# A change to a kernel

A Trainium2 kernel in Tile for eight cores. Each change is traced through the code before it is run; then its result is given, and at the end why.

## The inputs

From the reference program:

~~~python
kernel_name = 'mk_flamingo_gated_d1_seqx_r8_df9345'
~~~

The reference program's inputs, by name, type and shape, before any split over the cores:

~~~text
x: bfloat16 [8, 256, 128]
ctx_1024: bfloat16 [8, 256, 128]
g_xattn: bfloat16 [1]
g_ffn: bfloat16 [1]
L0_xattn_Wq: bfloat16 [128, 128]
L0_xattn_bq: bfloat16 [128]
L0_xattn_Wk: bfloat16 [128, 128]
L0_xattn_bk: bfloat16 [128]
L0_xattn_Wv: bfloat16 [128, 128]
L0_xattn_bv: bfloat16 [128]
L0_xattn_Er: bfloat16 [256, 8]
L0_ffn_gate_w: bfloat16 [15, 128]
L0_ffn_fc1_w: bfloat16 [15, 256, 128]
L0_ffn_fc1_b: bfloat16 [15, 256]
L0_ffn_geglu_mult: bfloat16 [15, 128]
L0_ffn_fc2_w: bfloat16 [15, 128, 128]
L0_ffn_fc2_b: bfloat16 [15, 128]
L0_ffn_s_fc1_w: bfloat16 [512, 128]
L0_ffn_s_fc1_b: bfloat16 [512]
L0_ffn_s_geglu_mult: bfloat16 [256]
L0_ffn_s_fc2_w: bfloat16 [128, 256]
L0_ffn_s_fc2_b: bfloat16 [128]
~~~

## The kernel

This version passes the check below.

~~~python
import concourse.bass as bass
from concourse import mybir
BF = mybir.dt.bfloat16
F32 = mybir.dt.float32
U32 = mybir.dt.uint32
ACT = mybir.ActivationFunctionType
ALU = mybir.AluOpType
AX = mybir.AxisListType
C0 = 4
IPW = 140
BIG = -1.0e30
SCALE = 8.0 ** -0.5
ALL8 = ("core_a", "core_b", "hbm")
def input_shard_spec():
    return {
        "x": (ALL8, None, None),
        "ctx_1024": (ALL8, None, None),
        "L0_ffn_s_fc1_w": (ALL8, None),
        "L0_ffn_s_fc1_b": (ALL8,),
        "L0_ffn_fc2_w": (None, ALL8, None),
        "L0_ffn_s_fc2_w": (ALL8, None),
    }
def kernel(tc, ins, outs):
    nc = tc.nc
    ET = mybir.EngineType
    with (
        tc.sbuf_pool(name="sb", bufs=1) as sb,
        tc.sbuf_pool(name="wk", bufs=3) as wk,
        tc.psum_pool(name="ps", bufs=2) as ps,
        tc.manual_schedule(engines={ET.PE, ET.Activation, ET.DVE, ET.Pool, ET.SP}),
    ):
        _body(nc, tc, ins, outs[0], sb, wk, ps)
def _body(nc, tc, ins, out, sb, wk, ps):
    def T(shape, name, dt=BF):
        return sb.tile(shape, dt, name=name)
    def mtile(shape, dt, name):
        return ps.tile(shape, dt, name=name, tag="m")
    x_sb = T([128, 2, 128], "x_sb")
    ctx_sb = T([128, 2, 128], "ctx_sb")
    ipad = T([128, IPW], "ipad")
    wqkv = T([128, 3, 128], "wqkv")
    wq2 = T([128, 128], "wq2")
    bk = T([128, 1], "bk")
    er = T([128, 2, 8], "er")
    m4 = T([128, 4], "m4")
    m16 = T([128, 16], "m16")
    mask1t = T([128, 16, 32], "mask1")
    ErS = T([128, 3, 384], "ErS")
    gx = T([128, 2], "gx")
    bv_bc = T([128, 128], "bv_bc")
    w1n = T([128, 4, 128], "w1n")
    wsn = T([64, 128], "wsn")
    w2n = T([120, 2, 128], "w2n")
    w2sn = T([16, 2, 128], "w2sn")
    slA = T([128, 64], "slA")
    slB = T([128, 784], "slB")
    GA = T([128, 8, 64], "GA")
    GB = T([128, 8, 784], "GB")
    mu = T([17, 128], "mu")
    gwn = T([16, 128], "gwn")
    fb = T([128, 128], "fb")
    wz = T([128, 256], "wz")
    eps = T([128, 1], "eps", F32)
    xh = T([128, 2, 128], "xh")
    erz = T([128, 2, 544], "erz")
    xT = T([128, 264], "xT")
    V1 = T([128, 2, 16, 9], "V1")
    xh2 = T([128, 2, 128], "xh2")
    comb = T([128, 2, 128], "comb")
    W1 = [T([128, 16, 32], f"W1_{i}") for i in range(8)]
    W2 = [T([128, 16, 11, 4], f"W2_{i}") for i in range(2)]
    PTa = T([128, 16, 256], "PTa")
    PTb = T([128, 16, 128], "PTb")
    qT = T([128, 256], "qT")
    kT = T([128, 256], "kT")
    cT = T([128, 256], "cT")
    wT = T([128, 3, 128], "wT")
    wqR = T([128, 16, 4, 8], "wqR")
    x1 = T([128, 2, 128], "x1", F32)
    xb = T([128, 2, 128], "xb", F32)
    nc.scalar.preload_act_table_set("natural_log_exp_and_others")
    nc.sync.dma_start(x_sb[:], ins["x"][0].rearrange("(p b) d -> p b d", b=2))
    nc.scalar.dma_start(er[:], ins["L0_xattn_Er"][:, :].rearrange("(b p) d -> p b d", p=128))
    nc.sync.dma_start(wqkv[:, 0, :], ins["L0_xattn_Wq"][:, :])
    with nc.allow_non_contiguous_dma(reason="bias columns"):
        nc.scalar.dma_start(wq2[:, 127:128], ins["L0_xattn_bq"][:].rearrange("(p o) -> p o", o=1))
    nc.sync.dma_start(ctx_sb[:], ins["ctx_1024"][0].rearrange("(p b) d -> p b d", b=2))
    nc.scalar.dma_start(wqkv[:, 1, :], ins["L0_xattn_Wk"][:, :])
    nc.sync.dma_start(wqkv[:, 2, :], ins["L0_xattn_Wv"][:, :])
    with nc.allow_non_contiguous_dma(reason="bias columns"):
        nc.sync.dma_start(bk[:], ins["L0_xattn_bk"][:].rearrange("(p o) -> p o", o=1))
    nc.sync.dma_start(wsn[:], ins["L0_ffn_s_fc1_w"][:, :])
    nc.sync.dma_start(w2n[:], ins["L0_ffn_fc2_w"][:, :, :].rearrange("e d f -> (e d) f").rearrange("(k p) f -> p k f", p=120))
    blk = (nc.sync.partition_id() * 15) // 4
    nc.sync.dma_start(w1n[:], ins["L0_ffn_fc1_w"][:, :, :].rearrange("e f d -> (e f) d")[bass.ds(blk * 128, 512), :]
                      .rearrange("(j p) d -> p j d", p=128))
    nc.sync.dma_start(slB[127:128, 0:512],
                      ins["L0_ffn_fc1_b"][:, :].rearrange("(o e) f -> o (e f)", o=1)[:, bass.ds(blk * 128, 512)])
    nc.sync.dma_start(w2sn[:], ins["L0_ffn_s_fc2_w"][:, :].rearrange("d (u f) -> d u f", u=2))
    nc.sync.dma_start(slA[127:128, :], ins["L0_ffn_s_fc1_b"][:].rearrange("(o f) -> o f", o=1))
    nc.sync.dma_start(mu[0:2, :], ins["L0_ffn_s_geglu_mult"][:].rearrange("(t p) -> t p", p=128))
    nc.sync.dma_start(mu[2:17, :], ins["L0_ffn_geglu_mult"][:, :])
    nc.sync.dma_start(gwn[0:15, :], ins["L0_ffn_gate_w"][:, :])
    nc.sync.dma_start(gx[:, 0:1], ins["g_xattn"][:].partition_broadcast(128))
    nc.sync.dma_start(gx[:, 1:2], ins["g_ffn"][:].partition_broadcast(128))
    nc.sync.dma_start(bv_bc[:], ins["L0_xattn_bv"][:].partition_broadcast(128))
    def zero(eng, ap):
        eng.memset(ap.bitcast(U32), 0)
    ident = ipad[:, C0:C0 + 128]
    mask1 = mask1t[:]
    zero(nc.vector, wz[:])
    zero(nc.vector, erz[:].rearrange("p a b -> p (a b)"))
    nc.vector.memset(eps[:], 1e-5)
    nc.vector.memset(xh[:, :, 127:128], 1.0)
    zero(nc.vector, xT[:, 256:264])
    zero(nc.gpsimd, ipad[:])
    nc.gpsimd.affine_select(out=ipad[:], in_=ipad[:], pattern=[[-1, IPW]], compare_op=ALU.not_equal, fill=1.0,
                            base=C0, channel_multiplier=1)
    with nc.allow_low_precision("sums of zeros and one 1"):
        nc.vector.tensor_reduce(m4[:], ident.rearrange("p (s i d) -> p i s d", s=4, i=4), AX.XY, ALU.add)
        nc.vector.tensor_reduce(m16[:], ident.rearrange("p (h d) -> p h d", d=8), AX.X, ALU.add)
    nc.vector.tensor_copy(mask1, m16[:].unsqueeze(2).to_broadcast([128, 16, 32]))
    zero(nc.gpsimd, ErS[:].rearrange("p a b -> p (a b)"))
    nc.gpsimd.affine_select(out=ErS[96:128, :, 256:384], in_=ErS[96:128, :, 256:384], pattern=[[0, 3], [-1, 128]],
                            compare_op=ALU.is_ge, fill=BIG, base=-1, channel_multiplier=1)
    for f in range(2):
        nc.gpsimd.tensor_copy(W2[f][96:128], ident[96:128, 96:100].unsqueeze(1).unsqueeze(1).to_broadcast([32, 16, 11, 4]))
    nc.gpsimd.memset(V1[:, :, :, 8:9], 1.0)
    bk32 = T([128, 1], "bk32", F32)
    nc.gpsimd.tensor_copy(bk32[:], bk[:])
    nc.gpsimd.memset(xh2[:, :, 127:128], 1.0)
    zero(nc.gpsimd, comb[:].rearrange("p a b -> p (a b)"))
    nc.gpsimd.memset(comb[:, :, 15:16], 1.0)
    zero(nc.gpsimd, fb[:])
    nc.gpsimd.dma_start(fb[0:15, :], ins["L0_ffn_fc2_b"][:, :])
    nc.gpsimd.dma_start(fb[15:16, :], ins["L0_ffn_s_fc2_b"][:].rearrange("(o d) -> o d", o=1))
    gws = T([16, 128], "gws")
    nc.gpsimd.tensor_tensor(gws[0:15, :], gwn[0:15, :], gwn[0:15, 127:128].to_broadcast([15, 128]), ALU.subtract)
    S0 = ps.tile([128, 2, 512], F32, name="S0", tag="S")
    def spin(n):
        for _ in range(n):
            nc.tensor.matmul(S0[:, 1, 0:256], wz[:, 0:128], wz[:], start=True, stop=True)
    spin(12)
    def stats(src):
        mv = wk.tile([128, 2, 2], F32, name="mv")
        st = wk.tile([128, 2, 6], F32, name="st")
        for b in range(2):
            nc.vector.bn_stats(st[:, b, :], src[:, b, :])
        for b in range(2):
            nc.vector.bn_aggr(mv[:, b, :], st[:, b, :])
        rs = wk.tile([128, 2], F32, name="rs")
        nc.scalar.activation(rs[:], mv[:, :, 1], ACT.Ln, bias=eps[:])
        nc.scalar.activation(rs[:], rs[:], ACT.Exp, scale=-0.5)
        return mv, rs
    def normed(src, dst, mv, rs):
        for b in range(2):
            nc.vector.tensor_scalar(dst[:, b, 0:127], src[:, b, 0:127], mv[:, b, 0:1], rs[:, b:b + 1],
                                    ALU.subtract, ALU.mult)
    mv1, rs1 = stats(x_sb)
    for b in range(2):
        nc.vector.tensor_copy(
            erz[:, b, :].rearrange("p (i c) -> p i c", c=136)[:, :, 0:128].rearrange(
                "p i (s e) -> p i s e", e=32)[:, :, 0:3, 0:8],
            er[:, b, :].unsqueeze(1).unsqueeze(1).to_broadcast([128, 4, 3, 8]))
    def e_mm(b):
        for i in range(4):
            nc.tensor.matmul(S0[:, 0, 128 * b:128 * b + 132], erz[:, b, 128 * i:128 * i + 128],
                             ipad[:, C0 - i:C0 - i + 132], start=(b == 0 and i == 0), stop=(b == 1 and i == 3),
                             skip_group_check=True)
    e_mm(0)
    nc.vector.tensor_scalar(wq2[:, 0:127], wqkv[:, 0, 0:127], wqkv[:, 0, 127:128], None, ALU.subtract)
    tq = mtile([128, 128], BF, "tq")
    nc.tensor.transpose(tq[:], wq2[:], ident)
    e_mm(1)
    normed(x_sb, xh, mv1, rs1)
    nc.scalar.copy(wT[:, 0, :], tq[:])
    nc.scalar.copy(wqR[:], tq[:].rearrange("p (h d) -> p h d", d=8).unsqueeze(2).to_broadcast([128, 16, 4, 8]))
    t1 = mtile([128, 2, 128], BF, "t1")
    for b in range(2):
        nc.tensor.transpose(t1[:, b, :], xh[:, b, :], ident)
    nc.vector.tensor_copy(xT[:, 0:256].rearrange("d (p b) -> d b p", b=2), t1[:])
    tkc = ps.tile([128, 2, 1024], BF, name="tkc", tag="S")
    for i in range(2):
        nc.tensor.transpose(tkc[:, 0, 128 * i:128 * i + 128], ctx_sb[:, i, :], ident)
    nc.vector.tensor_copy(cT[:].rearrange("d (p b) -> d b p", b=2), tkc[:, 0, 0:256].rearrange("d (b p) -> d b p", b=2))
    nc.tensor.transpose(tkc[:, 1, 0:128], wqkv[:, 1, :], ident)
    nc.scalar.copy(wT[:, 1, :], tkc[:, 1, 0:128])
    spin(1)
    for s in range(3):
        nc.scalar.copy(ErS[32 * s:32 * s + 32, s, 0:260], S0[32 * s:32 * s + 32, 0, 0:260])
    q_ps = mtile([128, 256], F32, "q_ps")
    nc.tensor.matmul(q_ps[:], wT[:, 0, :], xT[:, 0:256], start=True, stop=True)
    nc.vector.tensor_copy(qT[:], q_ps[:])
    def rp_mm(f, hb):
        xv = xT[:, 132 * f:132 * f + 132].rearrange("p (k s i) -> p k s i", s=3, i=4)
        rp = ps.tile([128, 8, 11, 4], F32, name="rp", tag="r")
        for h in range(8):
            for s in range(3):
                nc.tensor.matmul(rp[32 * s:32 * s + 32, h, :, :],
                                 wqR[:, 8 * hb + h, :, :].rearrange("p a b -> p (a b)"),
                                 xv[:, :, s, :], start=True, stop=True)
        return rp
    def build_w2(f, hb, rp):
        nc.vector.tensor_tensor(
            W2[f][0:96, 8 * hb:8 * hb + 8, :, :], rp[0:96],
            m4[0:96].unsqueeze(1).unsqueeze(1).to_broadcast([96, 8, 11, 4]), ALU.mult)
    def build_w1(ic):
        nc.vector.tensor_tensor(
            W1[ic][:], qT[:, 32 * ic:32 * ic + 32].unsqueeze(1).to_broadcast([128, 16, 32]), mask1, ALU.mult)
    build_w1(0)
    rp = rp_mm(0, 0)
    build_w2(0, 0, rp)
    k_ps = mtile([128, 256], F32, "k_ps")
    nc.tensor.matmul(k_ps[:], wT[:, 1, :], cT[:], start=True, stop=True)
    nc.scalar.activation(kT[:], k_ps[:], ACT.Identity, bias=bk32[:])
    build_w1(1)
    rp = rp_mm(0, 1)
    build_w2(0, 1, rp)
    rp10 = rp_mm(1, 0)
    tv = mtile([128, 128], BF, "tv")
    nc.tensor.transpose(tv[:], wqkv[:, 2, :], ident)
    nc.scalar.copy(wT[:, 2, :], tv[:])
    v_ps = mtile([128, 2, 128], F32, "v_ps")
    for b in range(2):
        nc.tensor.matmul(v_ps[:, b, :], cT[:, 128 * b:128 * b + 128], wT[:, 2, :], start=True, stop=True)
    nc.scalar.copy(V1[:, :, :, 0:8], v_ps[:].rearrange("p b (h d) -> p b h d", d=8))
    def score_bank(S, ic, jb):
        nc.tensor.matmul(S, kT[:, 128 * jb:128 * jb + 128], W1[ic][:], start=True, stop=False,
                         skip_group_check=True)
        for gi in range(8):
            g = 8 * ic + gi
            s, slot = g % 3, g // 3
            c0 = 255 - 4 * g + 128 * jb
            nc.tensor.matmul(S[:, :, 4 * gi:4 * gi + 4], ErS[:, s, c0:c0 + 128],
                             W2[slot // 11][:, :, slot % 11, :], start=False,
                             stop=(gi == 7), skip_group_check=True)
    def scores(icp, jb):
        S = ps.tile([128, 2, 16, 32], F32, name="S", tag="S")
        for u in range(2):
            score_bank(S[:, u, :, :], 2 * icp + u, jb)
        pt, i0 = (PTa, 64 * icp) if jb == 0 else (PTb, 64 * icp - 128)
        nc.scalar.activation(
            pt[:, :, i0:i0 + 64].rearrange("p h (u i) -> p u h i", u=2), S[:], ACT.Exp, scale=SCALE)
    scores(0, 0)
    build_w1(2)
    build_w1(3)
    rp11 = rp_mm(1, 1)
    scores(1, 0)
    build_w2(1, 0, rp10)
    build_w2(1, 1, rp11)
    build_w1(4)
    build_w1(5)
    build_w1(6)
    build_w1(7)
    w1s = T([128, 4, 128], "w1s")
    wss = T([64, 128], "wss")
    nc.vector.tensor_tensor(w1s[:], w1n[:], w1n[:, :, 127:128].to_broadcast([128, 4, 128]), ALU.subtract)
    nc.vector.tensor_tensor(wss[:], wsn[:], wsn[:, 127:128].to_broadcast([64, 128]), ALU.subtract)
    scores(2, 0)
    muT = T([128, 17], "muT")
    gT = T([128, 16], "gT")
    tm = mtile([128, 64], BF, "tm")
    tw = mtile([128, 864], BF, "tw")
    nc.tensor.transpose(tm[:, 0:17], mu[:], ident[0:17, 0:17])
    nc.tensor.transpose(tm[:, 32:47], gws[0:15, :], ident[0:15, 0:15])
    for j in range(4):
        nc.tensor.transpose(tw[:, 128 * j:128 * j + 128], w1s[:, j, :], ident)
    nc.tensor.transpose(tw[:, 784:848], wss[:], ident[0:64, 0:64])
    for u in range(2):
        nc.tensor.transpose(tw[:, 512 + 16 * u:528 + 16 * u], w2sn[:, u, :], ident[0:16, 0:16])
        nc.tensor.transpose(tw[:, 544 + 120 * u:664 + 120 * u], w2n[:, u, :], ident[0:120, 0:120])
    nc.vector.tensor_copy(muT[:], tm[:, 0:17])
    nc.vector.tensor_copy(gT[:, 0:15], tm[:, 32:47])
    nc.vector.tensor_copy(slA[0:127, :], tw[0:127, 784:848])
    nc.vector.tensor_copy(slB[0:127, 0:512], tw[0:127, 0:512])
    nc.vector.tensor_tensor(slB[:, 512:784].rearrange("p (u d) -> p u d", d=16),
                            tw[:, 512:784].rearrange("p (u d) -> p u d", d=16),
                            muT[:].unsqueeze(2).to_broadcast([128, 17, 16]), ALU.mult)
    with tc.collective(replica_groups=[list(range(8))], shared_outs=[GA[:], GB[:]], sems=1) as cc:
        (recv,) = cc.sems
        inc = cc.remote_dma_broadcast_einops(GA[:], slA[:], remote_sem=recv, repeat="R p f -> S p R f")
        inc += cc.remote_dma_broadcast_einops(GB[:], slB[:], remote_sem=recv, repeat="R p f -> S p R f")
        cc.wait_inc(recv, inc, acquire=[GA[:], GB[:]])
    scores(3, 0)
    tg = T([128, 2], "tg", F32)
    ta = T([128, 2], "ta", F32)
    tb = T([128, 2], "tb", F32)
    tsg = T([128, 2], "tsg", F32)
    nc.scalar.activation(ta[:], gx[:], ACT.Abs)
    nc.scalar.activation(tsg[:], gx[:], ACT.Sign)
    nc.scalar.activation(ta[:], ta[:], ACT.Exp, scale=-2.0)
    nc.vector.tensor_scalar(tb[:], ta[:], 1.0, None, ALU.add)
    nc.vector.reciprocal(tb[:], tb[:])
    nc.vector.tensor_scalar(ta[:], ta[:], -1.0, 1.0, ALU.mult, ALU.add)
    nc.vector.tensor_tensor(ta[:], ta[:], tb[:], ALU.mult)
    nc.vector.tensor_tensor(tg[:], ta[:], tsg[:], ALU.mult)
    nc.vector.scalar_tensor_tensor(
        xb[:], bv_bc[:].unsqueeze(1).to_broadcast([128, 2, 128]), tg[:, 0:1], x_sb[:], ALU.mult, ALU.add)
    scores(2, 1)
    scores(3, 1)
    def w1T(u, t):
        if u < 2:
            return GA[:].rearrange("p r f -> p (r f)")[:, 256 * t + 128 * u:256 * t + 128 * u + 128]
        k = 2 * (u - 2) + t
        r = max(r for r in range(8) if r * 15 // 4 <= k)
        j = k - r * 15 // 4
        return GB[:, r, 128 * j:128 * j + 128]
    def w2T(u):
        return GB[:, :, 512 + 16 * u:528 + 16 * u]
    def spin2(n):
        wp = ps.tile([128, 512], F32, name="wp", tag="r")
        for _ in range(n):
            nc.tensor.matmul(wp[:, 0:256], wz[:, 0:128], wz[:], start=True, stop=True)
    def weighted_values():
        O = mtile([128, 2, 16, 9], F32, "O")
        for b in range(2):
            for h in range(16):
                nc.tensor.matmul(O[:, b, h, :], PTa[:, h, :].rearrange("j (p b) -> j b p", b=2)[:, b, :],
                                 V1[:, 0, h, :], start=(b == 0 and h == 0), stop=False, skip_group_check=True)
        for b in range(2):
            for h in range(16):
                nc.tensor.matmul(O[64:128, b, h, :], PTb[:, h, :].rearrange("j (p b) -> j b p", b=2)[:, b, :],
                                 V1[:, 1, h, :], start=False, stop=True, skip_group_check=True)
        rec = wk.tile([128, 2, 16], F32, name="rec")
        nc.vector.reciprocal(rec[:], O[:, :, :, 8])
        at = wk.tile([128, 2, 16, 8], F32, name="at")
        nc.vector.scalar_tensor_tensor(
            at[:], O[:, :, :, 0:8], tg[:, 0:1],
            rec[:].unsqueeze(3).to_broadcast([128, 2, 16, 8]), ALU.mult, ALU.mult)
        nc.vector.tensor_tensor(x1[:], at[:].rearrange("p b h d -> p b (h d)"), xb[:], ALU.add)
    x2T = T([128, 256], "x2T")
    combT = T([128, 256], "combT")
    mine = T([128, 2, 128], "mine")
    def moe():
        spin2(20)
        mv, rs = stats(x1)
        normed(x1, xh2, mv, rs)
        t3 = mtile([128, 256], BF, "t3")
        for b in range(2):
            nc.tensor.transpose(t3[:, 128 * b:128 * b + 128], xh2[:, b, :], ident)
        nc.vector.tensor_copy(x2T[:], t3[:])
        groups = [(0, 1)] + [(2 + 2 * i, 3 + 2 * i) for i in range(7)] + [(16,)]
        XG, GE, XC, A, BB = {}, {}, {}, {}, {}
        def pe_xg(k):
            S = ps.tile([128, 2, 2, 256], F32, name="XG", tag="S")
            for t in (1, 0):
                for i, u in enumerate(groups[k]):
                    nc.tensor.matmul(S[:, 1 - t, i, :], w1T(u, t), x2T[:], start=True, stop=True)
            XG[k] = S
        def act_gelu(k):
            n = len(groups[k])
            GE[k] = wk.tile([128, 2, 256], BF, name="ge")
            nc.scalar.activation(GE[k][:, 0:n, :], XG[k][:, 0, 0:n, :], ACT.Gelu)
        def pe_b(k):
            B = ps.tile([128, 4, 256], BF, name="B", tag="r")
            e0 = groups[k][0] - 2
            for e in range(e0, min(15, e0 + 4)):
                for b in range(2):
                    nc.tensor.transpose(B[:, e - e0, 128 * b:128 * b + 128],
                                        comb[:, b, e:e + 1].to_broadcast([128, 128]), ident)
            BB[k], BB[k + 1] = B[:, 0:2, :], B[:, 2:4, :]
        def dve_t(k):
            n = len(groups[k])
            XC[k] = wk.tile([128, 2, 256], BF, name="xc")
            nc.vector.tensor_tensor(XC[k][:, 0:n, :], XG[k][:, 1, 0:n, :], GE[k][:, 0:n, :], ALU.mult)
            if k == 0:
                A[k] = XC[k]
        def dve_a(k):
            n = len(groups[k])
            A[k] = wk.tile([128, 2, 256], BF, name="a")
            nc.vector.tensor_tensor(A[k][:, 0:n, :], XC[k][:, 0:n, :], BB[k][:, 0:n, :], ALU.mult)
        def pe_y(k):
            for i, u in enumerate(groups[k]):
                for b in range(2):
                    nc.tensor.matmul(y[:, b, :], A[k][:, i, 128 * b:128 * b + 128], w2T(u),
                                     start=(k == 0 and i == 0 and b == 0), stop=(k == 8), skip_group_check=True)
        spin2(2)
        lg = mtile([128, 2, 16], F32, "lg")
        for b in range(2):
            nc.tensor.matmul(lg[:, b, 0:15], x2T[:, 128 * b:128 * b + 128], gT[:, 0:15], start=True, stop=True)
        mx = wk.tile([128, 2, 8], F32, name="mx")
        nmx = wk.tile([128, 2], F32, name="nmx")
        ex = wk.tile([128, 2, 15], F32, name="ex")
        em = wk.tile([128, 2, 15], F32, name="em")
        sa = wk.tile([128, 2], F32, name="sa")
        st3 = wk.tile([128, 2], F32, name="st3")
        for b in range(2):
            nc.vector.max(mx[:, b, :], lg[:, b, 0:15])
        nc.vector.tensor_scalar(nmx[:], mx[:, :, 0], -1.0, None, ALU.mult)
        for b in range(2):
            nc.scalar.activation(ex[:, b, :], lg[:, b, 0:15], ACT.Exp, bias=nmx[:, b:b + 1],
                                 accum_out=sa[:, b:b + 1])
        nc.scalar.preload_act_table_set("gelu_and_others")
        pe_xg(0)
        pe_xg(1)
        for b in range(2):
            nc.vector.scalar_tensor_tensor(em[:, b, :], lg[:, b, 0:15], mx[:, b, 2:3], ex[:, b, :],
                                           ALU.is_ge, ALU.mult, accum_out=st3[:, b:b + 1])
        nc.vector.scalar_tensor_tensor(st3[:], sa[:], 1e-20, st3[:], ALU.mult, ALU.add)
        nc.vector.reciprocal(st3[:], st3[:])
        nc.vector.tensor_tensor(comb[:, :, 0:15], em[:], st3[:].unsqueeze(2).to_broadcast([128, 2, 15]), ALU.mult)
        y = mtile([128, 2, 128], F32, "y")
        spin2(6)
        pe_b(1)
        tcm = mtile([128, 256], BF, "tcm")
        for b in range(2):
            nc.tensor.transpose(tcm[:, 128 * b:128 * b + 128], comb[:, b, :], ident)
        pe_b(3)
        for k in range(9):
            act_gelu(k)
            dve_t(k)
            if k >= 2:
                dve_a(k - 1)
            if k == 2:
                nc.vector.tensor_copy(combT[:], tcm[:])
            if k < 7:
                pe_xg(k + 2)
            if k in (3, 5):
                pe_b(k + 2)
            if k == 1:
                pe_y(0)
            if k >= 3:
                pe_y(k - 2)
        dve_a(8)
        pe_y(7)
        for b in range(2):
            nc.tensor.matmul(y[:, b, :], combT[:, 128 * b:128 * b + 128], fb[:], start=False, stop=False,
                             skip_group_check=True)
        pe_y(8)
        nc.vector.scalar_tensor_tensor(mine[:], y[:], tg[:, 1:2], x1[:], ALU.mult, ALU.add)
    weighted_values()
    moe()
    every = T([128, 8, 256], "every")
    with tc.collective(replica_groups=[list(range(8))], shared_outs=[every[:]], sems=1) as cc:
        (recv,) = cc.sems
        inc = cc.remote_dma_broadcast_einops(every[:], mine[:].rearrange("p b d -> p (b d)"), remote_sem=recv,
                                             repeat="R p f -> S p R f")
        cc.wait_inc(recv, inc, acquire=[every[:]])
    nc.sync.dma_start(out[:, :, :].rearrange("r (p b) d -> p r (b d)", b=2), every[:])
~~~

## The check

Each version is built for the chip and then run in the instruction-level simulator with its race detector on. The run must end, and the outputs must be finite and agree with the reference within bounds. A version can fail by a data race, a semaphore race, a deadlock, NaN or inf, wrong values, a read of memory that it has not written, or a refusal by the build. The simulator fills memory that was never written with NaN and refuses most reads of bytes that still belong to an earlier tile. Tile gives a tile its slot at its first write; tiles of one tag take their slots in the order in which the code first writes them, while other ready work may be reordered; a deadlock over slots is found when the kernel is built.

## Change 1, to the kernel above

~~~diff
--- before.py
+++ after.py
@@ -70,7 +70,7 @@
     W1 = [T([128, 16, 32], f"W1_{i}") for i in range(8)]
     W2 = [T([128, 16, 11, 4], f"W2_{i}") for i in range(2)]
     PTa = T([128, 16, 256], "PTa")
-    PTb = T([128, 16, 128], "PTb")
+    PTb = T([128, 16, 256], "PTb")
     qT = T([128, 256], "qT")
     kT = T([128, 256], "kT")
     cT = T([128, 256], "cT")
@@ -126,6 +126,7 @@
     for f in range(2):
         nc.gpsimd.tensor_copy(W2[f][96:128], ident[96:128, 96:100].unsqueeze(1).unsqueeze(1).to_broadcast([32, 16, 11, 4]))
     nc.gpsimd.memset(V1[:, :, :, 8:9], 1.0)
+    zero(nc.gpsimd, PTb[:, :, 0:128])
     bk32 = T([128, 1], "bk32", F32)
     nc.gpsimd.tensor_copy(bk32[:], bk[:])
     nc.gpsimd.memset(xh2[:, :, 127:128], 1.0)
@@ -136,10 +137,13 @@
     nc.gpsimd.dma_start(fb[15:16, :], ins["L0_ffn_s_fc2_b"][:].rearrange("(o d) -> o d", o=1))
     gws = T([16, 128], "gws")
     nc.gpsimd.tensor_tensor(gws[0:15, :], gwn[0:15, :], gwn[0:15, 127:128].to_broadcast([15, 128]), ALU.subtract)
-    S0 = ps.tile([128, 2, 512], F32, name="S0", tag="S")
+    def stile(shape, name, dt=F32):
+        return ps.tile(shape, dt, name=name, tag="S", bufs=4)
+    S0 = stile([128, 512], "S0")
+    wp0 = stile([128, 256], "wp0")
     def spin(n):
         for _ in range(n):
-            nc.tensor.matmul(S0[:, 1, 0:256], wz[:, 0:128], wz[:], start=True, stop=True)
+            nc.tensor.matmul(wp0[:], wz[:, 0:128], wz[:], start=True, stop=True)
     spin(12)
     def stats(src):
         mv = wk.tile([128, 2, 2], F32, name="mv")
@@ -152,10 +156,10 @@
         nc.scalar.activation(rs[:], mv[:, :, 1], ACT.Ln, bias=eps[:])
         nc.scalar.activation(rs[:], rs[:], ACT.Exp, scale=-0.5)
         return mv, rs
-    def normed(src, dst, mv, rs):
-        for b in range(2):
-            nc.vector.tensor_scalar(dst[:, b, 0:127], src[:, b, 0:127], mv[:, b, 0:1], rs[:, b:b + 1],
-                                    ALU.subtract, ALU.mult)
+    def normed(src, dst, mv, rs, eng1=nc.vector):
+        for b in range(2):
+            (eng1 if b else nc.vector).tensor_scalar(
+                dst[:, b, 0:127], src[:, b, 0:127], mv[:, b, 0:1], rs[:, b:b + 1], ALU.subtract, ALU.mult)
     mv1, rs1 = stats(x_sb)
     for b in range(2):
         nc.vector.tensor_copy(
@@ -164,7 +168,7 @@
             er[:, b, :].unsqueeze(1).unsqueeze(1).to_broadcast([128, 4, 3, 8]))
     def e_mm(b):
         for i in range(4):
-            nc.tensor.matmul(S0[:, 0, 128 * b:128 * b + 132], erz[:, b, 128 * i:128 * i + 128],
+            nc.tensor.matmul(S0[:, 128 * b:128 * b + 132], erz[:, b, 128 * i:128 * i + 128],
                              ipad[:, C0 - i:C0 - i + 132], start=(b == 0 and i == 0), stop=(b == 1 and i == 3),
                              skip_group_check=True)
     e_mm(0)
@@ -179,15 +183,16 @@
     for b in range(2):
         nc.tensor.transpose(t1[:, b, :], xh[:, b, :], ident)
     nc.vector.tensor_copy(xT[:, 0:256].rearrange("d (p b) -> d b p", b=2), t1[:])
-    tkc = ps.tile([128, 2, 1024], BF, name="tkc", tag="S")
+    tc_ = stile([128, 2, 128], "tc_", BF)
     for i in range(2):
-        nc.tensor.transpose(tkc[:, 0, 128 * i:128 * i + 128], ctx_sb[:, i, :], ident)
-    nc.vector.tensor_copy(cT[:].rearrange("d (p b) -> d b p", b=2), tkc[:, 0, 0:256].rearrange("d (b p) -> d b p", b=2))
-    nc.tensor.transpose(tkc[:, 1, 0:128], wqkv[:, 1, :], ident)
-    nc.scalar.copy(wT[:, 1, :], tkc[:, 1, 0:128])
+        nc.tensor.transpose(tc_[:, i, :], ctx_sb[:, i, :], ident)
+    tk = stile([128, 128], "tk", BF)
+    nc.tensor.transpose(tk[:], wqkv[:, 1, :], ident)
+    nc.vector.tensor_copy(cT[:].rearrange("d (p b) -> d b p", b=2), tc_[:])
+    nc.scalar.copy(wT[:, 1, :], tk[:])
     spin(1)
     for s in range(3):
-        nc.scalar.copy(ErS[32 * s:32 * s + 32, s, 0:260], S0[32 * s:32 * s + 32, 0, 0:260])
+        nc.scalar.copy(ErS[32 * s:32 * s + 32, s, 0:260], S0[32 * s:32 * s + 32, 0:260])
     q_ps = mtile([128, 256], F32, "q_ps")
     nc.tensor.matmul(q_ps[:], wT[:, 0, :], xT[:, 0:256], start=True, stop=True)
     nc.vector.tensor_copy(qT[:], q_ps[:])
@@ -204,8 +209,8 @@
         nc.vector.tensor_tensor(
             W2[f][0:96, 8 * hb:8 * hb + 8, :, :], rp[0:96],
             m4[0:96].unsqueeze(1).unsqueeze(1).to_broadcast([96, 8, 11, 4]), ALU.mult)
-    def build_w1(ic):
-        nc.vector.tensor_tensor(
+    def build_w1(ic, eng=nc.vector):
+        eng.tensor_tensor(
             W1[ic][:], qT[:, 32 * ic:32 * ic + 32].unsqueeze(1).to_broadcast([128, 16, 32]), mask1, ALU.mult)
     build_w1(0)
     rp = rp_mm(0, 0)
@@ -216,17 +221,15 @@
     build_w1(1)
     rp = rp_mm(0, 1)
     build_w2(0, 1, rp)
-    rp10 = rp_mm(1, 0)
     tv = mtile([128, 128], BF, "tv")
     nc.tensor.transpose(tv[:], wqkv[:, 2, :], ident)
     nc.scalar.copy(wT[:, 2, :], tv[:])
-    v_ps = mtile([128, 2, 128], F32, "v_ps")
-    for b in range(2):
-        nc.tensor.matmul(v_ps[:, b, :], cT[:, 128 * b:128 * b + 128], wT[:, 2, :], start=True, stop=True)
-    nc.scalar.copy(V1[:, :, :, 0:8], v_ps[:].rearrange("p b (h d) -> p b h d", d=8))
-    def score_bank(S, ic, jb):
-        nc.tensor.matmul(S, kT[:, 128 * jb:128 * jb + 128], W1[ic][:], start=True, stop=False,
+    def qk(ic, jb):
+        S = stile([128, 16, 32], "S")
+        nc.tensor.matmul(S[:], kT[:, 128 * jb:128 * jb + 128], W1[ic][:], start=True, stop=False,
                          skip_group_check=True)
+        return S
+    def rel_exp(S, ic, jb):
         for gi in range(8):
             g = 8 * ic + gi
             s, slot = g % 3, g // 3
@@ -234,29 +237,36 @@
             nc.tensor.matmul(S[:, :, 4 * gi:4 * gi + 4], ErS[:, s, c0:c0 + 128],
                              W2[slot // 11][:, :, slot % 11, :], start=False,
                              stop=(gi == 7), skip_group_check=True)
-    def scores(icp, jb):
-        S = ps.tile([128, 2, 16, 32], F32, name="S", tag="S")
-        for u in range(2):
-            score_bank(S[:, u, :, :], 2 * icp + u, jb)
-        pt, i0 = (PTa, 64 * icp) if jb == 0 else (PTb, 64 * icp - 128)
-        nc.scalar.activation(
-            pt[:, :, i0:i0 + 64].rearrange("p h (u i) -> p u h i", u=2), S[:], ACT.Exp, scale=SCALE)
-    scores(0, 0)
+        pt = PTa if jb == 0 else PTb
+        nc.scalar.activation(pt[:, :, 32 * ic:32 * ic + 32], S[:], ACT.Exp, scale=SCALE)
+    def scores(ic, jb):
+        rel_exp(qk(ic, jb), ic, jb)
+    S00 = qk(0, 0)
+    v_ps = mtile([128, 2, 128], F32, "v_ps")
+    for b in range(2):
+        nc.tensor.matmul(v_ps[:, b, :], cT[:, 128 * b:128 * b + 128], wT[:, 2, :], start=True, stop=True)
+    nc.scalar.copy(V1[:, :, :, 0:8], v_ps[:].rearrange("p b (h d) -> p b h d", d=8))
+    rp10 = rp_mm(1, 0)
+    S10 = qk(1, 0)
+    rel_exp(S00, 0, 0)
+    rel_exp(S10, 1, 0)
     build_w1(2)
     build_w1(3)
     rp11 = rp_mm(1, 1)
-    scores(1, 0)
+    scores(2, 0)
+    scores(3, 0)
     build_w2(1, 0, rp10)
     build_w2(1, 1, rp11)
     build_w1(4)
-    build_w1(5)
-    build_w1(6)
-    build_w1(7)
+    build_w1(5, nc.gpsimd)
+    build_w1(6, nc.gpsimd)
+    build_w1(7, nc.gpsimd)
     w1s = T([128, 4, 128], "w1s")
     wss = T([64, 128], "wss")
     nc.vector.tensor_tensor(w1s[:], w1n[:], w1n[:, :, 127:128].to_broadcast([128, 4, 128]), ALU.subtract)
     nc.vector.tensor_tensor(wss[:], wsn[:], wsn[:, 127:128].to_broadcast([64, 128]), ALU.subtract)
-    scores(2, 0)
+    scores(4, 0)
+    scores(5, 0)
     muT = T([128, 17], "muT")
     gT = T([128, 16], "gT")
     tm = mtile([128, 64], BF, "tm")
@@ -281,7 +291,8 @@
         inc = cc.remote_dma_broadcast_einops(GA[:], slA[:], remote_sem=recv, repeat="R p f -> S p R f")
         inc += cc.remote_dma_broadcast_einops(GB[:], slB[:], remote_sem=recv, repeat="R p f -> S p R f")
         cc.wait_inc(recv, inc, acquire=[GA[:], GB[:]])
-    scores(3, 0)
+    scores(6, 0)
+    scores(7, 0)
     tg = T([128, 2], "tg", F32)
     ta = T([128, 2], "ta", F32)
     tb = T([128, 2], "tb", F32)
@@ -296,8 +307,10 @@
     nc.vector.tensor_tensor(tg[:], ta[:], tsg[:], ALU.mult)
     nc.vector.scalar_tensor_tensor(
         xb[:], bv_bc[:].unsqueeze(1).to_broadcast([128, 2, 128]), tg[:, 0:1], x_sb[:], ALU.mult, ALU.add)
-    scores(2, 1)
-    scores(3, 1)
+    scores(4, 1)
+    scores(5, 1)
+    scores(6, 1)
+    scores(7, 1)
     def w1T(u, t):
         if u < 2:
             return GA[:].rearrange("p r f -> p (r f)")[:, 256 * t + 128 * u:256 * t + 128 * u + 128]
@@ -319,7 +332,7 @@
                                  V1[:, 0, h, :], start=(b == 0 and h == 0), stop=False, skip_group_check=True)
         for b in range(2):
             for h in range(16):
-                nc.tensor.matmul(O[64:128, b, h, :], PTb[:, h, :].rearrange("j (p b) -> j b p", b=2)[:, b, :],
+                nc.tensor.matmul(O[:, b, h, :], PTb[:, h, :].rearrange("j (p b) -> j b p", b=2)[:, b, :],
                                  V1[:, 1, h, :], start=False, stop=True, skip_group_check=True)
         rec = wk.tile([128, 2, 16], F32, name="rec")
         nc.vector.reciprocal(rec[:], O[:, :, :, 8])
@@ -331,44 +344,38 @@
     x2T = T([128, 256], "x2T")
     combT = T([128, 256], "combT")
     mine = T([128, 2, 128], "mine")
+    Bsb = T([128, 15, 256], "Bsb")
     def moe():
         spin2(20)
         mv, rs = stats(x1)
-        normed(x1, xh2, mv, rs)
+        normed(x1, xh2, mv, rs, nc.gpsimd)
         t3 = mtile([128, 256], BF, "t3")
         for b in range(2):
             nc.tensor.transpose(t3[:, 128 * b:128 * b + 128], xh2[:, b, :], ident)
         nc.vector.tensor_copy(x2T[:], t3[:])
         groups = [(0, 1)] + [(2 + 2 * i, 3 + 2 * i) for i in range(7)] + [(16,)]
-        XG, GE, XC, A, BB = {}, {}, {}, {}, {}
+        X, G, GE, XC, A = {}, {}, {}, {}, {}
         def pe_xg(k):
-            S = ps.tile([128, 2, 2, 256], F32, name="XG", tag="S")
-            for t in (1, 0):
+            G[k] = stile([128, 2, 256], "G")
+            X[k] = stile([128, 2, 256], "X")
+            for t, dst in ((1, G[k]), (0, X[k])):
                 for i, u in enumerate(groups[k]):
-                    nc.tensor.matmul(S[:, 1 - t, i, :], w1T(u, t), x2T[:], start=True, stop=True)
-            XG[k] = S
+                    nc.tensor.matmul(dst[:, i, :], w1T(u, t), x2T[:], start=True, stop=True)
         def act_gelu(k):
             n = len(groups[k])
             GE[k] = wk.tile([128, 2, 256], BF, name="ge")
-            nc.scalar.activation(GE[k][:, 0:n, :], XG[k][:, 0, 0:n, :], ACT.Gelu)
-        def pe_b(k):
-            B = ps.tile([128, 4, 256], BF, name="B", tag="r")
-            e0 = groups[k][0] - 2
-            for e in range(e0, min(15, e0 + 4)):
-                for b in range(2):
-                    nc.tensor.transpose(B[:, e - e0, 128 * b:128 * b + 128],
-                                        comb[:, b, e:e + 1].to_broadcast([128, 128]), ident)
-            BB[k], BB[k + 1] = B[:, 0:2, :], B[:, 2:4, :]
+            nc.scalar.activation(GE[k][:, 0:n, :], G[k][:, 0:n, :], ACT.Gelu)
         def dve_t(k):
             n = len(groups[k])
-            XC[k] = wk.tile([128, 2, 256], BF, name="xc")
-            nc.vector.tensor_tensor(XC[k][:, 0:n, :], XG[k][:, 1, 0:n, :], GE[k][:, 0:n, :], ALU.mult)
+            XC[k] = wk.tile([128, 2, 256], BF, name="xc", bufs=9)
+            nc.vector.tensor_tensor(XC[k][:, 0:n, :], X[k][:, 0:n, :], GE[k][:, 0:n, :], ALU.mult)
             if k == 0:
                 A[k] = XC[k]
-        def dve_a(k):
+        def mul_a(k, eng=nc.vector):
             n = len(groups[k])
-            A[k] = wk.tile([128, 2, 256], BF, name="a")
-            nc.vector.tensor_tensor(A[k][:, 0:n, :], XC[k][:, 0:n, :], BB[k][:, 0:n, :], ALU.mult)
+            e = groups[k][0] - 2
+            A[k] = wk.tile([128, 2, 256], BF, name="a", bufs=8)
+            eng.tensor_tensor(A[k][:, 0:n, :], XC[k][:, 0:n, :], Bsb[:, e:e + n, :], ALU.mult)
         def pe_y(k):
             for i, u in enumerate(groups[k]):
                 for b in range(2):
@@ -400,33 +407,27 @@
         nc.vector.reciprocal(st3[:], st3[:])
         nc.vector.tensor_tensor(comb[:, :, 0:15], em[:], st3[:].unsqueeze(2).to_broadcast([128, 2, 15]), ALU.mult)
         y = mtile([128, 2, 128], F32, "y")
-        spin2(6)
-        pe_b(1)
         tcm = mtile([128, 256], BF, "tcm")
         for b in range(2):
             nc.tensor.transpose(tcm[:, 128 * b:128 * b + 128], comb[:, b, :], ident)
-        pe_b(3)
+        nc.vector.tensor_copy(combT[:], tcm[:])
+        for e0, e1 in ((0, 8), (8, 15)):
+            nc.sync.dma_start(
+                Bsb[:, e0:e1, :].rearrange("p e t -> e p t"),
+                combT[e0:e1, :].unsqueeze(1).to_broadcast([e1 - e0, 128, 256]))
         for k in range(9):
             act_gelu(k)
             dve_t(k)
-            if k >= 2:
-                dve_a(k - 1)
-            if k == 2:
-                nc.vector.tensor_copy(combT[:], tcm[:])
             if k < 7:
                 pe_xg(k + 2)
-            if k in (3, 5):
-                pe_b(k + 2)
-            if k == 1:
+            if k == 0:
                 pe_y(0)
-            if k >= 3:
-                pe_y(k - 2)
-        dve_a(8)
-        pe_y(7)
-        for b in range(2):
-            nc.tensor.matmul(y[:, b, :], combT[:, 128 * b:128 * b + 128], fb[:], start=False, stop=False,
-                             skip_group_check=True)
-        pe_y(8)
+                for b in range(2):
+                    nc.tensor.matmul(y[:, b, :], combT[:, 128 * b:128 * b + 128], fb[:], start=False, stop=False,
+                                     skip_group_check=True)
+        for k in range(1, 9):
+            mul_a(k)
+            pe_y(k)
         nc.vector.scalar_tensor_tensor(mine[:], y[:], tg[:, 1:2], x1[:], ALU.mult, ALU.add)
     weighted_values()
     moe()
~~~

### Trace

**Step 1. Hunks in order.**
- `PTb` grows from [128,16,128] to [128,16,256].
- Pool zeroes `PTb[:, :, 0:128]`.
- Tag "S" goes from 2 slots of two banks to 4 slots of one bank through `stile`; `wp0` is new and takes the `spin` matmuls.
- `normed` gains `eng1`.
- `tkc` splits into `tc_` and `tk`.
- `build_w1` gains `eng`; `rp10` moves after `v_ps`.
- `scores` splits into `qk` and `rel_exp`, one 32-query chunk each.
- Chunks 5 to 7 of `W1` go to Pool.
- `O[64:128, ...]` becomes `O[:, ...]` for `PTb`.
- `Bsb` [128,15,256] replaces the PSUM tiles `B`; `G` and `X` replace `XG`; `xc` has 9 slots, `a` has 8.
- `combT` is copied earlier, and two SP DMAs fill `Bsb`.
- The `pe_y` calls move after the loop.

**Step 2. PSUM space.** "m" has 2 one-bank slots. "r" has 2: `rp` is 8·11·4·4 = 1408 bytes, `wp` 2048. "S" has 4, with every tile at most 2048 bytes (`S` is 16·32·4 = 2048, `G` 2·256·4 = 2048). The sum is 8 banks, and the PSUM page of the Trainium skill gives 8 banks per partition. All "S" tiles come from `stile`, so the count of 4 is uniform. SBUF grows by 4096 + 7680 + 6·1024 + 5·1024, about 22.5 KiB; the big tiles (`GB` 12.25 KiB, `PTa` 8, `W1` 8) leave the total far below the limit.

**Step 3. Can the four "S" slots deadlock early on?** First writes run `wp0` (spin(12)), `S0`, `tc_`, `tk`: four tiles, four slots. `spin(1)` is the last use of `wp0` and precedes `S00 = qk(0, 0)`. `S10` can take the slot of `S0` once the three `ErS` copies end; those precede the `kT` activation on ScalarE, and none of them needs `S10`. The chunk pair 2 and 3 takes the two slots then left free; `tc_` and `tk` are read by the `cT` copy and `wT[:, 1, :]`. No cycle appears.

**Step 4. Are the scores still indexed right?** For ic=0, g runs 0..7 and slots 0..2. For ic=3, g reaches 31, slot 10, so only `W2[0]` is read, and `build_w2(1, ...)` may follow `scores(3, 0)`. For ic=4, g=33 gives slot 11, `W2[1]`, written by then. For ic=7, g=63 gives slot 21, index 10. `qk` uses `start=True` over its whole bank; other matmuls between it and `rel_exp` write other banks, so the accumulation bits survive.

**Step 5. Who writes the new half of `PTb`?** `rel_exp` with jb=1 runs for ic 4..7 and writes columns 128..255. Columns 0..127 come from `zero(nc.gpsimd, PTb[:, :, 0:128])`. Its bitcast sees 128 bf16 per innermost run, an even count at byte offsets of 512 per row, so the words align. `O[:, b, h, :]` then adds exact zeros for p below 64. Values hold.

**Step 6. "r" and "m" slots.** `rp(0,0)`, `rp(0,1)`, `rp10`, `rp11` alternate over two slots, and each reuse follows its `build_w2` on VectorE. In "m", `tcm` is written before `y`; `tcm` follows `t3`, read into `x2T`, and `y` follows `lg`, whose last reader is the `em` loop. Neither wait depends on a later instruction.

**Step 7. Pool operands.** `build_w1(5, nc.gpsimd)` reads `qT` and `mask1`, both SBUF. `normed(..., nc.gpsimd)` reads `x1`, `mv`, `rs`, all SBUF. Pool touches no PSUM here. Each is per partition, so one Q7 core's own 16 partitions suffice; the producers are VectorE and ScalarE, ordered by Tile's semaphores. Pool needs nothing produced after the first collective in order to reach it: `slB` depends on PE, whose `scores(5, 0)` needs `W1[5]`, issued earlier on Pool.

**Step 8. The expert loop.** `pe_xg(0)` and `pe_xg(1)` fill four "S" slots. At k=0, `act_gelu(0)` and `dve_t(0)` free `G[0]` and `X[0]` for `pe_xg(2)`; at k=4, group 6 takes the slots freed by group 4; at k=6 `pe_xg(8)` is last. `pe_y(0)` starts `y` once, then the bias matmuls add, then k=1..8. `XC` holds 9 tiles in 9 slots. For k=8, e=14 and n=1, so `Bsb[:, 14:15, :]` is the last row. These indices agree with 15 experts.

**Step 9. How is `Bsb` written?** The source is `combT[e0:e1, :].unsqueeze(1).to_broadcast(...)`: dim 0 is the partition (8 then 7 experts), then a repeat of 128, then 256 elements. A repeated source is allowed. The destination is `Bsb[:, e0:e1, :].rearrange("p e t -> e p t")`. One row of `Bsb` is 15·256 = 3840 elements, so the pattern is [256, 8], [3840, 128], [1, 256]. Dim 0 steps 256 elements inside a partition, and dim 1 steps whole partitions.

**Step 10. Is that legal?** The DMA page states that the partition of an SBUF side comes from dim 0 only, and that later steps run inside that partition's row; the backend rejects the plain transposed form with NCC_IBIR661/662. Here the partition dim has been moved behind an element dim, which is a transposed form. The only exemption named, a destination walked through a shape register, is not visible in these lines. With fixed sizes 8, 128, 256 nothing turns the pattern back. If it were accepted under the flat reading, every partition p would receive `combT[e]` and the values would be right; under the chip's reading the steps of dim 1 would stay inside a partition's row and most partitions of `Bsb` would stay unwritten.

**Step 11. Remaining places.** SP issues both DMAs after the `combT` copy, and the `mul_a` calls wait for them; no cycle arises. Descriptor counts are about 1024 runs in all, far below 65,535 per engine.

**Step 12. Weighing.** Slots, banks, indices and engine operands close. The one line that does not close is `Bsb[:, e0:e1, :].rearrange("p e t -> e p t")` as an SBUF destination. The earliest place it would be met is the build, ahead of any wrong or unwritten byte in the run. The forecast is a refusal by the build, with real doubt, since a builder that lowers the pattern by flat addresses would let the version pass.

Verdict before the run: the build refuses it (chance of passing: 42 in 100).

### Result

The version was refused by the build.

~~~text
ValueError: I-714: neuron-cc cannot compile the DMA traced at kernel.py:474. Its destination access pattern on Bsb_567 is [[256, 8], [3840, 128], [1, 256]] ([step, count] in elements, after Bass reshaped it to match the other side), starting at element 0. Dim 0 has a step of 256, but dim 0 on SB visits partitions, which are 3840 elements apart in this tensor. To stay inside one partition, make that partition dim 0 with a count of 1 and put the steps in later dims, for example tile[p : p + 1, :].rearrange("o (a b) -> o a b", b=...). To visit several partitions, step a multiple of 3840 elements, or issue one DMA for each step of dim 0.
~~~

## Trying a fix

Step 10 found it: the message's destination pattern [[256, 8], [3840, 128], [1, 256]] puts the expert step 256 in dim 0, where only partitions, 3840 apart, may be stepped. One DMA per expert keeps partitions first; the second range, (8, 15), has the same slip.

~~~diff
--- before.py
+++ after.py
@@ -412,8 +412,6 @@
             nc.tensor.transpose(tcm[:, 128 * b:128 * b + 128], comb[:, b, :], ident)
         nc.vector.tensor_copy(combT[:], tcm[:])
-        for e0, e1 in ((0, 8), (8, 15)):
-            nc.sync.dma_start(
-                Bsb[:, e0:e1, :].rearrange("p e t -> e p t"),
-                combT[e0:e1, :].unsqueeze(1).to_broadcast([e1 - e0, 128, 256]))
+        for e in range(15):
+            nc.sync.dma_start(Bsb[:, e, :], combT[e:e + 1, :].to_broadcast([128, 256]))
         for k in range(9):
             act_gelu(k)
~~~

Each destination becomes [[3840, 128], [1, 256]], and 15 DMAs cover all of Bsb. The source repeats one row with step 0 in its partition dim, which is a multiple of any row length but may meet a stricter rule. No space is added, and the values match the old broadcast. The expert loop after this line has not yet been traced, so a second fault may show. Chance of passing: 62 in 100.

The patched version was refused by the build.

~~~text
AssertionError: AP partition dimension must have nonzero step
ant_traceback:   File "test.py", line 543, in test_kernel
_ret = kernel(tc, ins, outs)
File "kernel.py", line 32, in kernel
_body(nc, tc, ins, outs[0], sb, wk, ps)
File "kernel.py", line 431, in _body
moe()
File "kernel.py", line 415, in moe
nc.sync.dma_start(Bsb[:, e, :], combT[e:e + 1, :].to_broadcast([128, 256]))
I-714:  SP DMACopy wait:S[DVE_88]>=60 wait:S[DMAHW4_88]>=32 out=[sym_ap(Bsb_567)] in=[sym_ap(combT_565)] queue=qSPDynamicHW mode=Copy oob_is_err=True cce_op=AluOpType.bypass single_packet=False ant_dge_precooked=False  update:S[DMAHW4_88]+=16 layer=timed_kernel
~~~

### A second try, on top of the first

The first try cured the destination: the build now stops at its source, `combT[e:e + 1, :].to_broadcast([128, 256])`. Its one row is repeated by a step of 0 in dim 0, the partition dim, and the message requires a nonzero step there. So its patch fell short: a row of SBUF held by one partition cannot be repeated over 128 in dim 0. A repair has to cross partitions inside each operand's rules. The original kernel did this with TensorE: `comb[:, b, e:e + 1].to_broadcast([128, 128])` repeats along the free dim and its transpose lands on all partitions. The patch fills `Bsb` that way through the "r" tiles and VectorE copies, keeping `Bsb`, the later `mul_a` calls, `combT` and the split slots; only the DMA fill goes.

~~~diff
--- before.py
+++ after.py
@@ -412,6 +412,12 @@
             nc.tensor.transpose(tcm[:, 128 * b:128 * b + 128], comb[:, b, :], ident)
         nc.vector.tensor_copy(combT[:], tcm[:])
-        for e in range(15):
-            nc.sync.dma_start(Bsb[:, e, :], combT[e:e + 1, :].to_broadcast([128, 256]))
+        for e0 in range(0, 15, 4):
+            n = min(4, 15 - e0)
+            B = ps.tile([128, 4, 256], BF, name="B", tag="r")
+            for e in range(n):
+                for b in range(2):
+                    nc.tensor.transpose(B[:, e, 128 * b:128 * b + 128],
+                                        comb[:, b, e0 + e:e0 + e + 1].to_broadcast([128, 128]), ident)
+            nc.vector.tensor_copy(Bsb[:, e0:e0 + n, :], B[:, 0:n, :])
         for k in range(9):
             act_gelu(k)
~~~

Four `B` tiles of 2048 bytes share the two "r" banks; each reuse waits for a VectorE copy placed before the expert loop, and the transposes need only `comb` and `ident`, so no cycle forms. Rows 0 to 14 are all written, the last tile with 3 experts. PSUM stays at 8 banks. What remains is the loop, with its 9 `xc` and 8 `a` slots, and the Pool work. Chance of passing: 84 in 100.

The patched version passed the check.

The run confirms that, with both refused forms of the DMA fill gone, the build accepts the kernel and its outputs agree with the reference; it was not run on a chip. The patch cures the fault for the check. It keeps `Bsb` in SBUF and `mul_a` but gives up the SP fill: 30 transposes return to TensorE and four copies go to VectorE. No printed place is left to mend, and no other hunk was tested alone. The first try was wrong to say that the expert loop had not yet been traced: step 8 traces its slots and indices.

## Why change 1 failed

The SBUF and DMA pages of the Trainium skill take the partition of an SBUF operand from dim 0 alone. Putting experts first matched the source's shape and broke that rule. The first try showed the builder's rule for the other side: the partition dim must also have a nonzero step, so one partition's row cannot be spread by a repeat in dim 0.

Before the change `pe_b` spread each weight with a repeat along the free dim and a TensorE transpose into PSUM, where VectorE read it. Dim 0 stepped real partitions on both sides, and no DMA was involved.

On a chip. The build refuses this version, so no program exists and nothing reaches a chip.

The trace in hindsight. Steps 9 and 10 decided it, and both hold on the pattern and on the dim 0 rule. Step 1 is false in "The `pe_y` calls move after the loop": `pe_y(0)` stays inside it, now at k=0 instead of k=1, and only `pe_y(1)` to `pe_y(6)` move out, since `pe_y(7)` and `pe_y(8)` already stood after the loop. Step 11 is false in "about 1024 runs in all": 8·128 + 7·128 = 1920, still far below 65,535 per engine. The alternative outcomes in step 10 were guesses and were not run. The result settles the doubt of steps 10 and 12, whether the builder would lower the pattern by flat addresses: it refuses it. It does so without the codes NCC_IBIR661/662 that step 10 cites; I-714 names the DMA instruction, as the second message shows. The patched version passed with the slots, the `PTb` half and the Pool work unchanged, which agrees with steps 2 to 8 on those points.

To carry over. When a DMA's SBUF side is rearranged or broadcast to match the other side, write out the [step, count] list of both sides and check that dim 0 still steps whole partitions: here a multiple of 3840 elements on the destination, and never a step of 0 on an SBUF source.
